# A change to a kernel

A Trainium2 kernel in raw Bass. Each change is traced through the code before it is run; then its result is given, and at the end why.

## The inputs

From the reference program:

~~~python
kernel_name = 'mk_perceiver_d4_seqx_r4_9ec9ea'
~~~

The reference program's inputs, by name, type and shape:

~~~text
x: float32 [16, 64, 256]
ctx_1024: float32 [16, 1601, 256]
mask_Bx1xSxS2_ff0: float32 [16, 1, 64, 1601]
mask_Bx1x1xS2_if1: int32 [16, 1, 1, 1601]
L0_xattn_Wq: float32 [256, 256]
L0_xattn_bq: float32 [256]
L0_xattn_Wk: float32 [256, 256]
L0_xattn_bk: float32 [256]
L0_xattn_Wv: float32 [256, 256]
L0_xattn_bv: float32 [256]
L0_xattn_Wo: float32 [256, 256]
L0_xattn_bo: float32 [256]
L0_attn_w_in: float32 [768, 256]
L0_attn_w_out: float32 [256, 256]
L0_ffn_w_gate: float32 [768, 256]
L0_ffn_w_up: float32 [768, 256]
L0_ffn_w_down: float32 [256, 768]
L1_xattn_Wq: float32 [256, 256]
L1_xattn_bq: float32 [256]
L1_xattn_Wk: float32 [256, 256]
L1_xattn_bk: float32 [256]
L1_xattn_Wv: float32 [256, 256]
L1_xattn_bv: float32 [256]
L1_xattn_Wo: float32 [256, 256]
L1_xattn_bo: float32 [256]
L1_attn_Wq: float32 [256, 256]
L1_attn_bq: float32 [256]
L1_attn_Wk: float32 [256, 64]
L1_attn_bk: float32 [64]
L1_attn_Wv: float32 [256, 64]
L1_attn_bv: float32 [64]
L1_attn_Wo: float32 [256, 256]
L1_attn_bo: float32 [256]
L1_ffn_wf: float32 [256, 256]
L1_ffn_uf: float32 [256, 256]
L1_ffn_bf: float32 [256]
L1_ffn_wi: float32 [256, 256]
L1_ffn_ui: float32 [256, 256]
L1_ffn_bi: float32 [256]
L1_ffn_wc: float32 [256, 256]
L1_ffn_uc: float32 [256, 256]
L1_ffn_bc: float32 [256]
L1_ffn_wo: float32 [256, 256]
L1_ffn_uo: float32 [256, 256]
L1_ffn_bo: float32 [256]
L1_ffn_in_c: float32 [256]
L2_xattn_Wq: float32 [256, 256]
L2_xattn_bq: float32 [256]
L2_xattn_Wk: float32 [256, 256]
L2_xattn_bk: float32 [256]
L2_xattn_Wv: float32 [256, 256]
L2_xattn_bv: float32 [256]
L2_xattn_Wo: float32 [256, 256]
L2_xattn_bo: float32 [256]
L2_attn_Wq: float32 [256, 256]
L2_attn_Wk: float32 [256, 256]
L2_attn_Wv: float32 [256, 256]
L2_attn_Wo: float32 [256, 256]
L2_attn_q_scale: float32 [16]
L2_attn_k_scale: float32 [16]
L2_ffn_centroid: float32 [8, 256]
L2_ffn_Wg: float32 [8, 256, 684]
L2_ffn_bg: float32 [8, 684]
L2_ffn_W1: float32 [8, 256, 684]
L2_ffn_b1: float32 [8, 684]
L2_ffn_W2: float32 [8, 684, 256]
L2_ffn_b2: float32 [8, 256]
L3_xattn_Wq: float32 [256, 256]
L3_xattn_bq: float32 [256]
L3_xattn_Wk: float32 [256, 256]
L3_xattn_bk: float32 [256]
L3_xattn_Wv: float32 [256, 256]
L3_xattn_bv: float32 [256]
L3_xattn_Wp: float32 [256, 256]
L3_xattn_bp: float32 [256]
L3_attn_W_dq: float32 [128, 256]
L3_attn_W_uq: float32 [256, 128]
L3_attn_W_dkv: float32 [128, 256]
L3_attn_W_uk: float32 [256, 128]
L3_attn_W_uv: float32 [256, 128]
L3_attn_W_o: float32 [256, 256]
L3_ffn_router_w: float32 [8, 256]
L3_ffn_w1: float32 [8, 512, 256]
L3_ffn_b1: float32 [8, 512]
L3_ffn_w2: float32 [8, 256, 512]
L3_ffn_b2: float32 [8, 256]
~~~

## The kernel

This version passes the check below. Parts that the changes do not touch are left out, as marked.

~~~python
from contextlib import ExitStack
import numpy as np
import concourse.bass as bass
from concourse import mybir
from concourse.alu_op_type import AluOpType as ALU
F32 = mybir.dt.float32
F32R = mybir.dt.float32r
I32 = mybir.dt.int32
ACT = mybir.ActivationFunctionType
AX = mybir.AxisListType.X
RMAX = bass.bass_isa.ReduceOp.max
P = 128
B, S, D, H = 16, 64, 256, 16
HD = D // H
C = D // P
T = B * S // P
NT = B * S
KEYS = 1601
ROWS = 4
KT = -(-KEYS // P)
KEYS2 = KEYS + 1
KCH = [(0, 402), (402, 400), (802, 400), (1202, 400)]
BIG = 12582912.0
EPS = 1e-5
E_MOE, TOPK = 8, 2
BLOCK = 2 * P
BLOCKS = TOPK * NT // BLOCK + E_MOE - 1
NEG = -3.0e38
BIAS_COLS = ['L0_xattn_bq', 'L0_xattn_bk', 'L0_xattn_bv', 'L1_xattn_bq', 'L1_xattn_bk', 'L1_xattn_bv',
             'L1_attn_bq', 'L1_attn_bqs', 'L1_attn_bk', 'L1_attn_bks', 'L1_attn_bv',
             'L1_ffn_bf', 'L1_ffn_bi', 'L1_ffn_bc', 'L1_ffn_bo', 'L1_ffn_in_c',
             'L2_xattn_bq', 'L2_xattn_bk', 'L2_xattn_bv', 'L2_attn_q_scale', 'L2_attn_k_scale',
             'L3_xattn_bq', 'L3_xattn_bk', 'L3_xattn_bv']
BIAS_ROWS = ['L0_xattn_bo', 'L1_xattn_bo', 'L1_attn_bo', 'L2_xattn_bo', 'L3_xattn_bp']
CONSTS = [('ident', 128), ('pairblk', 32), ('pairmask', 2), ('headmask', 8), ('cosine', 64), ('sine', 64), ('before', 64)]
class Kernel:
    def __init__(self, nc, dram):
        self.nc, self.dram = nc, dram
        self.sems, self.counts, self.spare, self.nm = {}, {}, [], 0
        self.ps = nc.alloc_psum_tensor("ps", [P, 8, 512], F32)
        self.X = nc.alloc_sbuf_tensor("X", [P, T, D], F32)
        self.XNT = nc.alloc_sbuf_tensor("XNT", [P, C, NT], F32)
        self.cols = nc.alloc_sbuf_tensor("cols", [P, 2 * len(BIAS_COLS)], F32)
        self.cst = {n: nc.alloc_sbuf_tensor(f"c_{n}", [P, w], F32) for n, w in CONSTS}
        self.stats = nc.alloc_sbuf_tensor("stats", [P, T, 6], F32)
# ... lines 46 to 52 stand in the diff
            for n in ('sorted', 'done'):
                dram[f'{n}{L}'] = nc.dram_tensor(f"{n}{L}", (BLOCKS * BLOCK, D), F32).ap()
    def col(self, name):
        i = 2 * BIAS_COLS.index(name)
        return self.cols[:, i:i + 2]
class Stage:
    def __init__(self, k):
        self.k, self.begun, self.stack = k, dict(k.counts), ExitStack()
    def __getitem__(self, name):
        if name not in self.k.sems:
            if self.k.spare:
                self.k.sems[name], self.begun[name] = self.k.spare.pop()
            else:
                self.k.sems[name] = self.k.nc.alloc_semaphore(f"s{len(self.k.sems) + len(self.k.spare)}_{name}")
        return self.k.sems[name]
    def close(self, *names):
        for name in names:
            self.k.spare.append((self.k.sems.pop(name), self.k.counts.pop(name)))
        self.stack.close()
    def at(self, name, n):
        return self[name], self.begun.get(name, 0) + n
    def made(self, **signals):
        for name, n in signals.items():
            self.k.counts[name] = self.begun.get(name, 0) + n
    def tile(self, name, shape, dt=F32, stack=None):
        self.k.nm += 1
        return (stack or self.stack).enter_context(self.k.nc.sbuf_tensor(f"{name}_{self.k.nm}", shape, dt))
def by_rows(ap):
    return ap.rearrange("(c p) n -> p c n", p=P)
def load_state(k):
    nc, st = k.nc, Stage(k)
    def sp():
        sp = nc.sync
        for name, w in CONSTS:
            sp.dma_start(k.cst[name][:], k.dram[f"c_{name}"]).then_inc(st['const'], 16)
        sp.dma_start(k.cols[:], k.dram["bias_cols"]).then_inc(st['const'], 16)
        sp.dma_start(k.X[:], k.dram["x"].rearrange("(t p) d -> p t d", p=P)).then_inc(st['x_in'], 16)
        sp.wait_ge(*st.at('const', 16 * len(CONSTS) + 16))
# ... lines 91 to 97 stand in the diff
    sp()
    dve()
    nc.all_engine_barrier()
def store_state(k):
    nc, st = k.nc, Stage(k)
    nc.all_engine_barrier()
    nc.sync.dma_start(k.dram["out"].rearrange("(t p) d -> p t d", p=P), k.X[:]).then_inc(st['x_out'], 16)
    nc.sync.wait_ge(*st.at('x_out', 16))
def layernorm_dve(k, st, xn):
    v = k.nc.vector
    for t in range(T):
        v.bn_aggr(k.mv[:, t, :], k.stats[:, t, :]).then_inc(st['ln_mv'], 1)
    v.wait_ge(*st.at('ln_mv', T))
    v.tensor_scalar(k.rstd[:], k.mv[:, :, 1], EPS, None, ALU.add).then_inc(st['ln_var'], 1)
    v.wait_ge(*st.at('ln_std', 1))
    v.reciprocal(k.rstd[:], k.rstd[:]).then_inc(st['ln_rstd'], 1)
    v.wait_ge(*st.at('ln_rstd', 1))
    for t in range(T):
        v.tensor_scalar(xn[:, t, :], k.X[:, t, :], k.mv[:, t, 0:1], k.rstd[:, t:t + 1], ALU.subtract,
                        ALU.mult).then_inc(st['xn'], 1)
    st.made(ln_mv=T, ln_var=1, ln_rstd=1, xn=T)
def layernorm_act(k, st):
    k.nc.scalar.wait_ge(*st.at('ln_var', 1))
    k.nc.scalar.activation(k.rstd[:], k.rstd[:], ACT.Sqrt).then_inc(st['ln_std'], 1)
    layernorm_act_turned(k, st)
    st.made(ln_std=1)
def layernorm_act_turned(k, st):
    a = k.nc.scalar
    for tp in range(T // 2):
        a.wait_ge(*st.at('xn_turned', tp + 1))
        a.copy(k.XNT[:, :, tp * 256:(tp + 1) * 256],
               k.ps[:, 6 + tp % 2, :].rearrange("p (c t) -> p c t", c=C)).then_inc(st['xnt'], 1)
    st.made(xnt=T // 2)
def layernorm_pe(k, st, xn):
    pe = k.nc.tensor
    for tp in range(T // 2):
        if tp >= 2:
            pe.wait_ge(*st.at('xnt', tp - 1))
# ... lines 136 to 142 left out
    st.made(xn_turned=T // 2)
# ... lines 144 to 152 left out
    st.made(o_mm=T)
# ... lines 154 to 160 left out
    st.made(x_added=T)
# ... lines 162 to 170 left out
    st.made(o_turned=T // 2)
# ... lines 172 to 180 left out
    st.made(x_pair=T // 2)
def add_row_pool(k, st, after):
# ... lines 183 to 185 left out
    g.tensor_tensor(k.X[:], k.X[:], k.row[:].unsqueeze(1).broadcast_to([P, T, D]), ALU.add).then_inc(st['row_added'], 1)
    st.made(row_added=1)
def project_pe(k, st, w, src, banks, mm, out, first=0):
# ... lines 189 to 194 left out
            for c in range(nin):
                made = pe.matmul(k.ps[:, bank, :], w[:, c, m * P:(m + 1) * P], src[:, c, n * 512:(n + 1) * 512],
                                 start=(c == 0), stop=(c == nin - 1))
            made.then_inc(st[mm], 1)
            i += 1
def project_act(k, st, dst, banks, mm, out, bias=None, first=0):
    a, i = k.nc.scalar, first
    for m in range(dst.shape[1]):
        for n in range(NT // 512):
            a.wait_ge(*st.at(mm, i + 1))
            o, s = dst[:, m, n * 512:(n + 1) * 512], k.ps[:, banks[(i - first) % len(banks)], :]
            if bias is None:
                a.copy(o, s).then_inc(st[out], 1)
            else:
                a.activation(o, s, ACT.Identity, bias=bias[:, m:m + 1]).then_inc(st[out], 1)
            i += 1
def project_dve(k, st, dst, banks, mm, out, scale, bias=None, first=0):
    v, i = k.nc.vector, first
    for m in range(dst.shape[1]):
        for n in range(NT // 512):
            v.wait_ge(*st.at(mm, i + 1))
            v.tensor_scalar(dst[:, m, n * 512:(n + 1) * 512], k.ps[:, banks[(i - first) % len(banks)], :],
                            bias[:, m:m + 1] if bias is not None else 0.0, scale, ALU.add,
                            ALU.mult).then_inc(st[out], 1)
            i += 1
class Tally:
    def __init__(self, st, name):
        self.st, self.name, self.n = st, name, 0
    def up(self):
        self.n += 1
        return self.st[self.name], 1
    def now(self):
        return self.st.at(self.name, self.n)
    def close(self):
        self.st.made(**{self.name: self.n})
PASSES = ((0, 0), (1, 0), (0, 1))
HALVES = 2 * B
STEPS = (KT + 1) // 2
# ... lines 233 to 238 stand in the diff
    st = Stage(k)
    wk, wv = (st.tile(n, [P, 2, C, D], F32R) for n in ('wk', 'wv'))
    raw_ctx = [st.tile(f"raw_ctx{i}", [P, C, KCH[0][1]]) for i in range(2)]
    ctx = st.tile("ctx", [P, 2, C, KEYS2], F32R)
    keys = [st.tile(f"keys{g}", [P, 2, KEYS2], F32R) for g in range(2)]
    wout = st.tile("wout", [P, C, D])
    mk = [st.tile(f"mk{i}", [P, KEYS]) for i in range(2)] if mask else None
# ... lines 246 to 252 stand in the diff
    nmx = st.tile("nmx", [P, ROWS])
    den = [st.tile(f"den{i}", [P, ROWS]) for i in range(2)]
    rden = st.tile("rden", [P, ROWS])
    diag = st.tile("diag", [P, ROWS, P])
# ... lines 257 to 262 stand in the diff
    xn = early[:, 0:T * D].rearrange("p (t d) -> p t d", t=T)
    wq, raw_wk, raw_wv = (early[:, (T + C * i) * D:(T + C * i + C) * D].rearrange("p (c d) -> p c d", c=C) for i in range(3))
    def width(i):
        return min(KCH[i][1], KEYS - KCH[i][0])
    def columns(i):
        return slice(KCH[i][0], KCH[i][0] + width(i))
    def ctx_chunk(b, i):
        return dram['ctx_t'][b].rearrange("(c p) n -> p c n", p=P)[:, :, columns(i)]
    def load_mask(b):
        sem = st[f'mask{b % 2}']
        if mask == 'add':
            nc.sync.dma_start(mk[b % 2][0:S, :], dram['mask_f'][b]).then_inc(sem, 16)
            nc.sync.dma_start(mk[b % 2][S:P, :], dram['mask_f'][b]).then_inc(sem, 16)
        else:
            nc.sync.dma_start(mk[b % 2][:].bitcast(I32), dram['mask_i'][b].partition_broadcast(P)).then_inc(sem, 16)
    per_mask = 32 if mask == 'add' else 16
    def mask_row(b):
        if mask == 'add':
            p = nc.gpsimd
            p.wait_ge(*st.at(f'mask{b % 2}', per_mask * (b // 2 + 1)))
            p.tensor_scalar(mk[b % 2][:], mk[b % 2][:], -1.0e9, None, ALU.mult).then_inc(st['mk'], 1)
        else:
            v = nc.vector
            v.wait_ge(*st.at(f'mask{b % 2}', per_mask * (b // 2 + 1)))
            v.tensor_scalar(mk[b % 2][:], mk[b % 2][:].bitcast(I32), 0, -10000.0, ALU.is_equal,
                            ALU.mult).then_inc(st['mk'], 1)
            v.wait_ge(*st.at('mk', b + 1))
            v.tensor_scalar(kept[:], mk[b % 2][:], -1.0, None, ALU.is_ge).then_inc(st['kept'], 1)
    def weights_out(n):
        return st.at('w_lo', n)
    def key_bank(h, i):
        return (UNIT, TURNED + 1, TURNED, UNIT)[i] if h < 2 else UNIT
    def value_bank(b, n):
        if n == 6:
            return TURNED + 1
        return (TURNED, UNIT, TURNED + 1)[n % 3] if b == 0 else UNIT
    def turn_bank(u, i):
        return 0 if u == LAST and i % 2 else TURNED
    def blocks(i):
        return [x for x in (2 * i, 2 * i + 1) if x < KT]
    def rows_of(x):
        return min(P, KEYS - x * P)
    def steps():
        for u in range(-2, HALVES):
            for i in range(STEPS):
                chunk = i // 2 if i % 2 == 0 and u + 2 < HALVES else None
                pairs = []
                if u // 2 + 1 < B:
                    pairs = [i // 2 + 3 * (u % 2)] if i % 2 else [6] if i == 6 and u % 2 else []
                yield u, i, u >= 0, 0 <= u + 1 < HALVES and i < CH, chunk, pairs
    def values_by_act(n):
        return n in (0, 1, 3, 4)
    def values_out(b, n):
        if values_by_act(n):
            return st.at('v_act', 4 * b + (0, 1, 3, 4).index(n) + 1)
        return st.at('v_dve', 3 * b + (2, 5, 6).index(n) + 1)
    def turned_out(u, i):
        if u == LAST:
            return st.at('pt_dve' if i % 2 else 'pt_act', (3 if i % 2 else 4) * u + i // 2 + 1)
        return st.at('pt_act', 4 * u + i + 1) if i < 4 else st.at('pt_dve', 3 * u + i - 3)
    def turned_by_act(u, i):
        return i % 2 == 0 if u == LAST else i < 4
    def keys_out(h, i):
        return st.at('kf' if mask == 'fill' else 'k_lo', CH * h + i + 1)
# ... lines 327 to 333 stand in the diff
            sp.dma_start(tile, by_rows(dram[name + n])).then_inc(st[n], 16)
            sp.dma_start(first_ctx[:, :, columns(i)], ctx_chunk(0, i)).then_inc(st[f'first{i}'], 16)
        sp.dma_start(first_ctx[:, :, columns(3)], ctx_chunk(0, 3)).then_inc(st['first3'], 16)
        if mask:
            load_mask(0)
        sp.dma_start(wout[:], by_rows(dram[name + wo])).then_inc(st['wout'], 16)
        sp.dma_start(k.row[:], dram['bias_rows'][BIAS_ROWS.index(name + bo)].partition_broadcast(P)).then_inc(st['row'], 16)
        for b in range(1, B):
            if mask:
                if b >= 2:
                    sp.wait_ge(*st.at('nmx', 2 * (b - 1)))
                load_mask(b)
            for i in range(CH):
                if b > 1 or i >= 2:
# ... lines 348 to 354 stand in the diff
        def bank(n):
            if n in free:
                pe.wait_ge(*free[n])
        def scores(h, i):
            b, g = h // 2, h % 2
            k0, kw = KCH[i]
            pe.wait_ge(*st.at('k_lo', CH * h + i + 1))
            if i == 0:
                pe.wait_ge(*st.at('q_lo', b + 1))
            for m, (qp, kp) in enumerate(PASSES):
                for r in range(ROWS):
                    if m == 0:
                        bank(r)
                        free[r] = st.at('s_out', ROWS * (CH * h + i) + r + 1)
                    rows = slice(32 * r, 32 * r + 32)
                    mm = pe.matmul(ps[:, r, 0:kw], q_parts[b % 2][rows, qp, g, :], keys[g][rows, kp, k0:k0 + kw],
                                   start=(m == 0), stop=(m == 2))
            mm.then_inc(st['s_mm'], 1)
        def turn(u, i):
            if i == 0:
                pe.wait_ge(*st.at('exp', ROWS * (u + 1)))
            for a, x in enumerate(blocks(i)):
                w = rows_of(x)
                bank(turn_bank(u, i) + a)
                free[turn_bank(u, i) + a] = turned_out(u, i)
                for r in range(ROWS):
                    mm = pe.transpose(ps[0:w, turn_bank(u, i) + a, r * P:(r + 1) * P], prob[u % 2][:, r, x * P:x * P + w],
                                      cst['ident'][:])
            mm.then_inc(st['t_mm'], 1)
        def make_keys(h, i):
            b, g = h // 2, h % 2
            k0, kw = KCH[i]
            to = key_bank(h, i)
            bank(to)
            free[to] = keys_out(h, i)
            if h == 0 and i == 0:
                pe.wait_ge(*weights_out(1))
            if g == 0:
# ... lines 393 to 411 left out
        def weighted(u, i):
            b, g = u // 2, u % 2
            if i == 0:
                pe.wait_ge(*values_out(b, 4))
                pe.wait_ge(*values_out(b, 6))
                if u:
                    pe.wait_ge(*st.at('both', u))
            pe.wait_ge(*turned_out(u, i))
            for a, x in enumerate(blocks(i)):
                w = rows_of(x)
                for r in range(ROWS):
                    mm = pe.matmul(ps[32 * r:32 * r + 32, HEADS, g * P:(g + 1) * P],
                                   vals[b % 2][0:w, x, (ROWS * g + r) * 32:(ROWS * g + r + 1) * 32],
                                   prob_t[0:w, ring(u, i), a, r * P:(r + 1) * P], start=(x == 0), stop=(x == KT - 1))
            mm.then_inc(st['pv_mm'], 1)
# ... lines 427 to 430 left out
            for r in range(ROWS):
                mm = pe.matmul(ps[32 * r:32 * r + 32, HEADS, 2 * P:3 * P], cst['pairblk'][:], diag[:, r, :], start=True,
                               stop=True)
            mm.then_inc(st['rm_mm'], 1)
        def project_queries(n):
            if n == 0:
                pe.wait_ge(*st.at('Wq', 16))
                pe.wait_ge(*st.at('xnt', T // 2))
            for m in range(C):
                for c in range(C):
                    mm = pe.matmul(ps[:, 2 * n + m, :], wq[:, c, m * P:(m + 1) * P], qt[:, c, n * 512:(n + 1) * 512],
                                   start=(c == 0), stop=(c == C - 1))
                mm.then_inc(st['q_mm'], 1)
                free[2 * n + m] = st.at('q', C * n + m + 1)
        def project_out(t):
            pe.wait_ge(*st.at('heads', 4 * (t + 1)))
            if t == 0:
                pe.wait_ge(*st.at('wout', 16))
            bank(UNIT)
            free[UNIT] = st.at('x_added', t + 1)
            for c in range(C):
                mm = pe.matmul(ps[:, UNIT, 0:D], qt[:, c, t * P:(t + 1) * P], wout[:, c, :], start=(c == 0), stop=(c == C - 1))
            mm.then_inc(st['o_mm'], 1)
        layernorm_pe(k, st, xn)
        free[UNIT] = st.at('xnt', T // 2)
        for u, i, attend, score, chunk, pairs in steps():
            if score:
                scores(u + 1, i)
            if attend:
                turn(u, i)
            if 6 in pairs:
                make_values(u // 2 + 1, 6)
            if chunk is not None:
                make_keys(u + 2, chunk)
            elif pairs:
                make_values(u // 2 + 1, pairs[0])
            if u == -2 and i in (2, 4):
                project_queries(i // 2 - 1)
# ... lines 469 to 480 stand in the diff
        w, nb = rows_of(blocks(i)[-1]), len(blocks(i))
        copy(prob_t[0:w, ring(u, i), 0:nb, :], ps[0:w, turn_bank(u, i):turn_bank(u, i) + nb, :]).then_inc(st[sem], 1)
# ... lines 483 to 490 stand in the diff
             ps[0:w, value_bank(b, n), 0:nb * D].rearrange("p (t d) -> p t d", d=D)).then_inc(st[sem], 1)
    def dve():
        v = nc.vector
        def queries_out(n):
            v.wait_ge(*st.at('q_mm', C * (n + 1)))
            for m in range(C):
                v.tensor_scalar(qt[:, m, n * 512:(n + 1) * 512], ps[:, 2 * n + m, :], k.col(name + 'bq')[:, m:m + 1],
                                scale, ALU.add, ALU.mult).then_inc(st['q'], 1)
        def add_out(t):
            if t == 0:
                v.wait_ge(*st.at('row_added', 1))
            v.wait_ge(*st.at('o_mm', t + 1))
            v.tensor_tensor(k.X[:, t, :], ps[:, UNIT, 0:D], k.X[:, t, :], ALU.add).then_inc(st['x_added'], 1)
            v.wait_ge(*st.at('x_added', t + 1))
            v.bn_stats(k.stats[:, t, :], k.X[:, t, :])
        def largest(h, i):
            k0, vw, b = KCH[i][0], width(i), h // 2
            v.wait_ge(*st.at('s_mm', CH * h + i + 1))
            if mask and i == 0 and h % 2 == 0:
                v.wait_ge(*st.at('mk', b + 1))
            if i == 0 and h == 0:
                v.wait_ge(*st.at('ctx_lo', CH))
            if i == 0 and h == 1:
                v.wait_ge(*weights_out(2))
            for r in range(ROWS):
                o = prob[h % 2][:, r, k0:k0 + vw]
                if mask:
                    v.tensor_tensor_reduce(o, ps[:, r, 0:vw], mk[b % 2][:, k0:k0 + vw], 1.0, NEG, ALU.add, ALU.max,
                                           mx[:, r, i:i + 1]).then_inc(st['s_out'], 1)
                else:
                    v.tensor_scalar(o, ps[:, r, 0:vw], 0.0, NEG, ALU.add, ALU.max,
                                    accum_out=mx[:, r, i:i + 1]).then_inc(st['s_out'], 1)
            if i == CH - 1:
                v.wait_ge(*st.at('s_out', ROWS * CH * (h + 1)))
                if h:
                    v.wait_ge(*st.at('exp', ROWS * h))
                v.tensor_reduce(nmx[:], mx[:], AX, ALU.max, negate=True).then_inc(st['nmx'], 1)
        def keys_high(h, i):
            k0, vw, g = KCH[i][0], width(i), h % 2
            bias = k.col(name + 'bk')[:, g:g + 1]
            v.wait_ge(*st.at('k_mm', CH * h + i + 1))
            if mask == 'fill':
                v.wait_ge(*st.at('kept', h // 2 + 1))
                if CH * h + i >= 2:
                    v.wait_ge(*st.at('k_lo', CH * h + i - 1))
                v.scalar_tensor_tensor(kf[:, i % 2, 0:vw], ps[:, key_bank(h, i), 0:vw], bias, kept[:, k0:k0 + vw], ALU.add,
                                       ALU.mult).then_inc(st['kf'], 1)
            else:
                v.tensor_scalar(keys[g][:, 0, k0:k0 + vw], ps[:, key_bank(h, i), 0:vw], bias, None, ALU.add).then_inc(st['k_hi_dve'], 1)
        def keys_low(h, i):
            k0, vw, g = KCH[i][0], width(i), h % 2
            if i < 2:
                v.wait_ge(*st.at('k_hi_act', 2 * h + i + 1))
            else:
                v.wait_ge(*st.at('k_hi_dve', 2 * h + i - 1))
            v.scalar_tensor_tensor(keys[g][:, 1, k0:k0 + vw], ps[:, key_bank(h, i), 0:vw], k.col(name + 'bk')[:, g:g + 1],
                                   keys[g][:, 0, k0:k0 + vw].bitcast(F32), ALU.add, ALU.subtract).then_inc(st['k_lo'], 1)
        def denominators(u):
            v.wait_ge(*st.at('exp', ROWS * (u + 1)))
            if u:
                v.wait_ge(*st.at('diag', ROWS * u))
            v.reciprocal(rden[:], den[u % 2][:]).then_inc(st['rden'], 1)
        def outputs(u):
            b, g = u // 2, u % 2
            v.wait_ge(*st.at('rm_mm', u + 1))
            v.tensor_copy(rmask[:], ps[:, HEADS, 2 * P:3 * P]).then_inc(st['rmask'], 1)
            v.wait_ge(*st.at('pv_mm', STEPS * (u + 1)))
            v.wait_ge(*st.at('rmask', u + 1))
            v.tensor_tensor(both[:], ps[:, HEADS, g * P:(g + 1) * P], rmask[:], ALU.mult).then_inc(st['both'], 1)
            v.wait_ge(*st.at('both', u + 1))
# ... lines 561 to 566 stand in the diff
        if mask == 'fill':
            mask_row(0)
        for u, i, attend, score, chunk, pairs in steps():
            b = u // 2 + 1
            if u == -2 and i in (3, 5):
                queries_out(i // 2 - 1)
            if score:
                largest(u + 1, i)
            if i == 4 and attend:
                denominators(u)
            if attend and not turned_by_act(u, i):
                turned_ready(v, u, i)
                turned_copy(v.tensor_copy, 'pt_dve', u, i)
            for n in pairs:
                if not values_by_act(n):
                    v.wait_ge(*st.at('v_mm', 7 * b + n + 1))
                    values_copy(v.tensor_copy, 'v_dve', b, n)
            if chunk is not None:
                if mask == 'fill' or chunk >= 2:
                    keys_high(u + 2, chunk)
                if mask != 'fill':
                    keys_low(u + 2, chunk)
            if i == 0 and u >= 1:
                outputs(u - 1)
            if u >= LAST - 1:
                for t in out_tiles(u, i):
                    add_out(t)
            if mask == 'fill' and i == 6 and u % 2 and b + 1 < B:
                mask_row(b + 1)
        outputs(LAST)
        add_out(T - 1)
    def act():
        a = nc.scalar
        def exponentials(h, r):
            if r == 0:
                a.wait_ge(*st.at('nmx', h + 1))
                if h >= 2:
                    a.wait_ge(*st.at('rden', h - 1))
            a.activation(prob[h % 2][:, r, :], prob[h % 2][:, r, :], ACT.Exp, bias=nmx[:, r:r + 1],
# ... lines 606 to 635 left out
        for u, i, attend, score, chunk, pairs in steps():
            b = u // 2 + 1
            if attend and turned_by_act(u, i):
# ... lines 639 to 651 left out
    def pool():
# ... lines 653 to 694 left out
        for u, i, attend, score, chunk, pairs in steps():
# ... lines 696 to 702 left out
            if i == 4 and attend:
# ... lines 704 to 706 left out
                for r in range(ROWS):
                    p.tensor_tensor(diag[:, r, :], cst['ident'][:], rden[:, r:r + 1].broadcast_to([P, P]),
# ... lines 709 to 721 left out
    st.made(Wk=16, Wv=16, Wq=16, wout=16, row=16, ln_std=1, q_mm=2 * C, q=2 * C, w_hi=2, w_lo=2, padded=1, ctx_hi=CH,
            ctx_own=CH * (B - 1), ctx_lo=CH * B, ctx0=32 * (B - 1), ctx1=32 * (B - 1), k_mm=CH * n, k_lo=CH * n, v_mm=7 * B,
            v_act=4 * B, v_dve=3 * B, q_heads=2 * B, q_hi=B, q_lo=B, s_mm=CH * n, s_out=ROWS * CH * n, nmx=n, exp=ROWS * n,
            rden=n, diag=ROWS * n, t_mm=STEPS * n, pt_act=4 * n, pt_dve=3 * n, pv_mm=STEPS * n, rm_mm=n, rmask=n, both=n,
# ... lines 726 to 728 left out
        st.made(mask0=per_mask * B // 2, mask1=per_mask * B // 2, mk=B)
    if mask == 'fill':
        st.made(kf=CH * n, kept=B, k_hi_own=CH * n)
    else:
        st.made(k_hi_act=2 * n, k_hi_dve=2 * n)
    nc.all_engine_barrier()
    st.stack.close()
def self_attention(k, L, scale, table):
    nc, ps, cst, XNT, dram = k.nc, k.ps, k.cst, k.XNT, k.dram
    name = f"L{L}_attn_"
    st = Stage(k)
# ... lines 740 to 743 left out
    shapes = ({'W_dqT': (D, P), 'W_dq': (P, D), 'W_uqT': (P, D), 'W_dkvT': (D, P), 'W_uk': (D, P), 'W_uv': (D, P),
               'W_oT': (D, D)} if L == 3 else
              {n: (D, D) for n in ('Wq', 'Wk', 'Wv', 'Wo', *(('Wqs', 'Wks') if L == 1 else ()))})
    w = {n: st.tile(n, [P, rows // P, cols]) for n, (rows, cols) in shapes.items()}
    row = name + 'bo' in BIAS_ROWS
    headblk = st.tile("headblk", [P, P]) if L == 2 else None
    n_loads = 2 + len(w) + (L == 2)
    def begin_sp():
# ... lines 752 to 756 left out
        if L == 2:
# ... lines 758 to 770 left out
        st.made(row=16)
    st.made(weights=16 * n_loads)
    bv, src = None, XNT
    wv, wo = w.get('Wv'), w.get('Wo')
    if L == 0:
# ... lines 776 to 779 left out
        st.made(q_mm=4, q_out=4, k_mm=4, k_out=4)
    elif L == 1:
        rotated(k, st, name, w, qt, kt, scale)
        bv = k.col(name + 'bv')
    elif L == 2:
# ... lines 785 to 798 left out
    silu_v = st.tile("silu_v", [P, T, 2 * D]) if L == 2 else None
# ... lines 800 to 805 left out
    def double(u):
# ... lines 807 to 809 left out
        for c in range(nsrc):
            for bb in range(2):
                a.copy(xd[u % 2][:, c, bb], src[:, c, u * P + bb * S:u * P + (bb + 1) * S].unsqueeze(1)
                       .broadcast_to([P, 2, S])).then_inc(st['xd'], 1)
    def values(u):
        pe = nc.tensor
        pe.wait_ge(*st.at('xd', 2 * nsrc * (u + 1)))
        if u:
            pe.wait_ge(*(st.at('silu_v', u) if L == 2 else st.at('vb', u)))
# ... lines 819 to 823 left out
    if L == 2:
# ... lines 825 to 834 left out
    def pe():
        pe = nc.tensor
        for step, u in rounds(('scores', 1), ('weighted', 4), ('values', 1), ('transposes', 3)):
# ... lines 838 to 848 left out
            elif step == 'weighted':
# ... lines 850 to 861 left out
            elif step == 'values':
                if L != 2:
# ... lines 864 to 874 left out
    def dve():
        v = nc.vector
        for step, u in rounds(('exponentials', 2), ('operands', 0), ('normalize', 3), ('outputs', 4)):
            m3 = u % 3
            if step == 'operands':
# ... lines 880 to 882 left out
                for bb in range(2):
                    v.tensor_tensor(kb[u % 2][:, 0, bb, :].rearrange("p (h k) -> p h k", k=S),
                                    kt[:, 0, u * P + bb * S:u * P + (bb + 1) * S].unsqueeze(1).broadcast_to([P, H // 2, S]),
                                    cst['headmask'][:].unsqueeze(2).broadcast_to([P, H // 2, S]),
                                    ALU.mult).then_inc(st['kb_dve'], 1)
            elif step == 'exponentials':
                if L == 2:
# ... lines 890 to 895 left out
                v.tensor_tensor(vb[m3][:], values_of, vmask[:].unsqueeze(1).broadcast_to([P, 2, D]),
# ... lines 897 to 908 left out
                v.tensor_tensor(pr[m3][:], pr[m3][:], mx[m3][:].unsqueeze(2).broadcast_to([P, H, S]),
# ... lines 910 to 924 left out
    def act():
        a = nc.scalar
        for step, u in rounds(('exponentials', 2), ('double', 0), ('transposes', 3)):
# ... lines 928 to 930 left out
            elif step == 'double':
                if L != 2:
# ... lines 933 to 939 left out
    def pool():
        p = nc.gpsimd
        for step, u in rounds(('operands', 0), ('normalize', 3)):
            if step == 'operands':
                if u >= 2:
                    p.wait_ge(*st.at('ss_mm', u - 1))
                for bb in range(2):
                    p.tensor_tensor(kb[u % 2][:, 1, bb, :].rearrange("p (h k) -> p h k", k=S),
                                    kt[:, 1, u * P + bb * S:u * P + (bb + 1) * S].unsqueeze(1).broadcast_to([P, H // 2, S]),
                                    cst['headmask'][:].unsqueeze(2).broadcast_to([P, H // 2, S]),
                                    ALU.mult).then_inc(st['kb_pool'], 1)
            else:
                p.wait_ge(*st.at('srec', u + 1))
                p.tensor_tensor(pr[u % 3][:], pr[u % 3][:], mx[u % 3][:].unsqueeze(2).broadcast_to([P, H, S]),
# ... lines 954 to 958 left out
    st.made(xd=2 * nsrc * T, sv_mm=T, q2=T, kb_dve=2 * T, kb_pool=2 * T, ss_mm=T, sb=2 * T, smx=T, shifted=T, sexp=T,
            ssum=T, srec=T, probs=T, st_mm=2 * T, pt=2 * T, vb=T, so_mm=T, ot=2 * T)
# ... lines 961 to 969 left out
def rotated(k, st, name, w, qt, kt, scale):
# ... lines 971 to 976 left out
    def table(x, c, name):
        x = x[:, c, :].rearrange("p (b s) -> p b s", s=S)
        return x, x, cst[name][:].unsqueeze(1).broadcast_to([P, B, S])
# ... lines 980 to 1000 left out
    st.made(rot_mm=16, rot_out=16, rot_cos=4, rot_sin=4, rot_sum=4)
# ... lines 1002 to 1059 left out
    st.made(silu_mm=n_blocks, squares=n_blocks, norm_mm=n_blocks, norm=n_blocks, by_norm=n_blocks, rad=2 * n_blocks,
            silu_v=T)
# ... lines 1062 to 1093 left out
    st.made(uq_mm=C, uq_out=C, uv_mm=1, uk_mm=1, lat_mm=2, lat_out=2, ckv_mm=2, ckv_out=2)
# ... lines 1095 to 1099 left out
    st.made(q_mm=4, q_out=4, k_mm=4, k_out=4)
    return veff, ckv
def quantized_ffn(k):
# ... lines 1103 to 1106 left out
    st = Stage(k)
# ... lines 1108 to 1129 left out
    def buffer_free(engine, what):
        if use[what] >= N_ROUNDED:
            old = order[use[what] - N_ROUNDED]
            if old[0] == 'sig':
                engine.wait_ge(*st.at('gated', old[1] + 1))
            else:
                engine.wait_ge(*at_quantized(old))
# ... lines 1137 to 1207 left out
    def dve():
# ... lines 1209 to 1231 left out
        def quantize_weight(w, tmp):
            wb = w[:].rearrange("p c (b i) -> p (c b) i", i=32)
            tb = tmp[:].rearrange("p c (b i) -> p (c b) i", i=32)
            wide = [sc[:, s, :].unsqueeze(2).broadcast_to([P, wb.shape[1], 32]) for s in range(2)]
# ... lines 1236 to 1305 left out
    st.made(weights=48, w_quant=3, turn_mm=9, w_turned=9, up_mm=2 * NF, up_out=2 * NF, gate_mm=2 * NF, gate_out=2 * NF,
            o_mm=T, scaled=len(quantized), quantized=len(quantized), sigmoid=NF, gated=NF, hidden=NF, step_big=5,
            step_all=5, step_ready=5, x_added=T)
    nc.all_engine_barrier()
    st.close('w_quant', 'turn_mm', 'w_turned', 'quantized', 'scaled', 'sigmoid', 'gated', 'hidden', 'step_big')
def recurrent_ffn(k):
    nc, ps = k.nc, k.ps
    st = Stage(k)
# ... lines 1314 to 1353 left out
            for i in range(3):
                a.wait_ge(*st.at('gate_sum', 3 * t + i + 1))
                a.activation(gates[:, i], gates[:, i], ACT.Tanh if i == 2 else ACT.Sigmoid).then_inc(st['gate_act'], 1)
        a.wait_ge(*st.at('uo_mm', 1))
        a.wait_ge(*st.at('cell', B + 1))
        a.copy(gates[:, 0], ps[:, 0, 0:C * S].rearrange("p (c s) -> p c s", c=C)).then_inc(st['uo_out'], 1)
        for c in range(C):
            a.wait_ge(*st.at('out_sum', c + 1))
            a.activation(out[:, c, :], out[:, c, :], ACT.Tanh).then_inc(st['out_tanh'], 1)
    def dve():
        v = nc.vector
        layernorm_dve(k, st, xn)
        v.tensor_copy(cell[:], k.col('L1_ffn_in_c').unsqueeze(2).broadcast_to([P, C, S])).then_inc(st['cell'], 1)
        v.wait_ge(*st.at('pre_out', 16))
        for t in range(B):
            v.wait_ge(*st.at('cell', t + 1))
            for i in range(3):
                v.wait_ge(*st.at('gate_mm', 3 * t + i + 1))
                v.tensor_tensor(gates[:, i], ps[:, i, 0:C * S].rearrange("p (c s) -> p c s", c=C),
                                pre[:, i, :, t * S:(t + 1) * S], ALU.add).then_inc(st['gate_sum'], 1)
            v.wait_ge(*st.at('gate_act', 3 * t + 1))
            v.tensor_tensor(cell[:], cell[:], gates[:, 0], ALU.mult).then_inc(st['cell_kept'], 1)
            v.wait_ge(*st.at('gate_act', 3 * t + 3))
            v.tensor_tensor(gates[:, 1], gates[:, 1], gates[:, 2], ALU.mult).then_inc(st['cell_new'], 1)
            v.wait_ge(*st.at('cell_kept', t + 1))
            v.wait_ge(*st.at('cell_new', t + 1))
            v.tensor_tensor(cell[:], cell[:], gates[:, 1], ALU.add).then_inc(st['cell'], 1)
        v.wait_ge(*st.at('uo_out', 1))
        for c in range(C):
            o = out[:, c, :].rearrange("p (b s) -> p b s", s=S)
            v.tensor_tensor(o, o, gates[:, 0, c, :].unsqueeze(1).broadcast_to([P, B, S]), ALU.add).then_inc(st['out_sum'], 1)
        add_transposed_dve(k, st)
    sp()
    pe()
    act()
    dve()
    st.made(weights=16 * len(w), pre_mm=16, pre_out=16, cell=B + 1, gate_mm=3 * B, gate_sum=3 * B, gate_act=3 * B,
            cell_kept=B, cell_new=B, uo_mm=1, uo_out=1, out_sum=C, out_tanh=C)
# ... lines 1392 to 1403 stand in the diff
    mine = logits[:].unsqueeze(3).broadcast_to([P, T, n, n])
    others = logits[:].unsqueeze(2).broadcast_to([P, T, n, n])
    before = k.cst['before'][:].rearrange("p (a b) -> p a b", a=n).unsqueeze(1).broadcast_to([P, T, n, n])
    top = st.tile("top", [P, T])
    larger, equal = st.tile("larger", [P, T, n, n]), st.tile("equal", [P, T, n, n])
    over = top[:].unsqueeze(2).broadcast_to([P, T, n])
    v.tensor_tensor(larger[:], others, mine, ALU.is_gt).then_inc(*did.up())
    v.tensor_tensor(equal[:], others, mine, ALU.is_equal).then_inc(*did.up())
    v.wait_ge(*did.now())
    v.tensor_tensor(equal[:], equal[:], before, ALU.mult).then_inc(*did.up())
    v.wait_ge(*did.now())
    v.tensor_tensor(larger[:], larger[:], equal[:], ALU.add).then_inc(*did.up())
    v.wait_ge(*did.now())
    v.tensor_reduce(chosen[:], larger[:], AX, ALU.add).then_inc(*did.up())
    v.wait_ge(*did.now())
    v.tensor_scalar(chosen[:], chosen[:], TOPK - 0.5, None, ALU.is_lt).then_inc(st['chosen'], 1)
    v.tensor_reduce(top[:], logits[:], AX, ALU.max).then_inc(*did.up())
    v.wait_ge(*did.now())
    v.tensor_tensor(logits[:], logits[:], over, ALU.subtract).then_inc(st['route_shifted'], 1)
    v.wait_ge(*st.at('chosen', 1))
    v.tensor_tensor(larger[:], chosen[:].unsqueeze(2).broadcast_to([P, T, n, n]), before, ALU.mult).then_inc(*did.up())
    v.wait_ge(*did.now())
    first, second = st.tile("first", [P, T, n]), st.tile("second", [P, T, n])
    v.tensor_reduce(first[:], larger[:], AX, ALU.add).then_inc(*did.up())
    v.wait_ge(*did.now())
    v.scalar_tensor_tensor(first[:], first[:], 0.5, chosen[:], ALU.is_lt, ALU.mult).then_inc(*did.up())
    v.wait_ge(*did.now())
    v.tensor_tensor(second[:], chosen[:], first[:], ALU.subtract).then_inc(*did.up())
    v.wait_ge(*st.at('route_exp', 1))
    v.tensor_tensor(logits[:], logits[:], chosen[:], ALU.mult).then_inc(*did.up())
    v.wait_ge(*did.now())
    v.tensor_reduce(top[:], logits[:], AX, ALU.add).then_inc(*did.up())
    v.wait_ge(*did.now())
    v.reciprocal(top[:], top[:]).then_inc(*did.up())
    v.wait_ge(*did.now())
    v.tensor_tensor(logits[:], logits[:], over, ALU.mult).then_inc(st['routed'], 1)
    did.close()
    return first, second
def expert_places_dve(k, st, counted, block_no, part, first, second, weights, row_of, place, share):
    v, n = k.nc.vector, E_MOE
    did = Tally(st, 'place_dve')
    before = k.cst['before'][:].rearrange("p (a b) -> p a b", a=n)
    taken, start, grid = st.tile("taken", [P, n]), st.tile("start", [P, n]), st.tile("grid", [P, n, n])
    end, ended, which = st.tile("end", [P, n]), st.tile("ended", [P, BLOCKS, n]), st.tile("which", [P, BLOCKS])
# ... lines 1448 to 1453 left out
    v.tensor_tensor(grid[:], taken[:].unsqueeze(1).broadcast_to([P, n, n]), before, ALU.mult).then_inc(*did.up())
# ... lines 1455 to 1460 left out
    v.tensor_tensor(ended[:], end[:].unsqueeze(1).broadcast_to([P, BLOCKS, n]),
                    block_no.unsqueeze(2).broadcast_to([P, BLOCKS, n]), ALU.is_le).then_inc(*did.up())
    v.tensor_tensor(pos[:], counted[:, 0:T, :], start[:].unsqueeze(1).broadcast_to([P, T, n]), ALU.add).then_inc(*did.up())
# ... lines 1464 to 1479 left out
def expert_ffn(k, L):
    nc, ps, XNT, dram = k.nc, k.ps, k.XNT, k.dram
    name = f"L{L}_ffn_"
    gated = L == 2
# ... lines 1484 to 1492 left out
    sorted_rows, done_rows = dram[f'sorted{L}'], dram[f'done{L}']
    st = Stage(k)
    router = st.tile("router", [P, C, n])
    bout = st.tile("bout", [n, D])
    places = st.tile("places", [P, 2 * P + BLOCKS + 1])
    lower, ones, block_no, part = places[:, 0:P], places[:, P:2 * P], places[:, 2 * P:2 * P + BLOCKS], places[:, 2 * P + BLOCKS:]
# ... lines 1499 to 1505 left out
    row_of, place = st.tile("row_of", [P, BLOCKS], I32), st.tile("place", [P, 2, T], I32)
# ... lines 1507 to 1520 left out
    def sp():
# ... lines 1522 to 1531 left out
        for j in range(BLOCKS):
            if j + 2 < BLOCKS:
# ... lines 1534 to 1538 left out
    def pe():
# ... lines 1540 to 1559 left out
        for t in range(T):
            mm = pe.matmul(ps[:, COUNTS, (t + 1) * n:(T + 1) * n].rearrange("p (t e) -> p t e", e=n), ones,
                           chosen_none[:, t:t + 1, :].broadcast_to([P, T - t, n]), start=False, stop=(t == T - 1))
# ... lines 1563 to 1618 left out
        for j in range(BLOCKS):
            hidden(j)
            if j + 1 < BLOCKS:
# ... lines 1622 to 1624 left out
        out(BLOCKS - 1)
    def act():
# ... lines 1627 to 1660 left out
        for j in range(BLOCKS):
            for q in range(PAIRS):
# ... lines 1663 to 1678 left out
                if j + 1 < BLOCKS and q < NP - 1:
# ... lines 1680 to 1684 left out
            if j + 1 < BLOCKS:
                rows_high(j + 1)
                cut(j + 1, NP - 1)
    def pool():
# ... lines 1689 to 1696 left out
        p.wait_ge(*st.at(f'cleared{L}', 16))
# ... lines 1698 to 1702 left out
        for j in range(BLOCKS):
# ... lines 1704 to 1707 left out
            if j + 2 < BLOCKS:
# ... lines 1709 to 1711 left out
        p.wait_ge(*st.at('w_lo', NP * BLOCKS))
        p.wait_ge(*st.at('bias', BLOCKS))
        for i in range(2):
            p.wait_ge(*st.at(f'stored{i}', 16 * ((BLOCKS + 1 - i) // 2)))
# ... lines 1716 to 1719 left out
    def dve():
# ... lines 1721 to 1759 left out
        for j in range(BLOCKS):
            for q in range(PAIRS):
# ... lines 1762 to 1775 left out
                if q == 0 and j + 1 < BLOCKS:
                    copy_bias(j + 1)
            if j + 1 < BLOCKS:
# ... lines 1779 to 1781 left out
        block_out(BLOCKS - 1)
# ... lines 1783 to 1798 left out
    st.made(route_in=48, route_mm=1, logits=1, route_shifted=1, route_exp=1, chosen=1, routed=1, rank_mm=1, row_of=1, place=1,
            share=1, we_mm=T, we_out=T, bias_mm=T, bias_added=T, sent=32 * T, raw_in0=16 * ((BLOCKS + 1) // 2),
            raw_in1=16 * (BLOCKS // 2), rows_in0=16 * ((BLOCKS + 1) // 2), rows_in1=16 * (BLOCKS // 2),
            stored0=16 * ((BLOCKS + 1) // 2), stored1=16 * (BLOCKS // 2), bias=BLOCKS, w_hi=NP * BLOCKS, w_lo=NP * BLOCKS,
            x_mm=BLOCKS, x_hi=BLOCKS, x_lo=BLOCKS, up_mm=NF * BLOCKS, up_out=NF * BLOCKS, hid_hi=PAIRS * BLOCKS,
            hid_lo=PAIRS * BLOCKS, o_mm=BLOCKS, done=BLOCKS, x_added=2 * T)
    st.made(**{f'back{t}': 32 for t in range(T)})
    if gated:
        st.made(gate_out=NF * BLOCKS, squares=1, sq_mm=1, sq_out=1, distance=1)
# ... lines 1808 to 1826 left out
    out['before'] = np.tile((e[None] < e[:, None]).reshape(1, -1), (P, 1))
# ... lines 1828 to 1836 left out
def weight_rows(into, outof, biases, rows):
# ... lines 1838 to 1840 left out
    for w, width in [(outof, D)] + [(b[:, :, None], 1) for b in biases]:
        w = w.reshape(E_MOE, -1, rows, width).transpose(0, 2, 1, 3).reshape(E_MOE, rows, -1)
        cols.append(np.concatenate([w, np.zeros((E_MOE, P - rows, w.shape[2]), w.dtype)], axis=1))
    return np.concatenate(cols, axis=2).reshape(E_MOE * P, -1)
def lay_out(inp):
# ... lines 1846 to 1861 left out
    for L in (0, 1, 2, 3):
        for n in ('Wq', 'Wk', 'Wv', 'Wo' if L < 3 else 'Wp'):
            w = a[f'L{L}_xattn_{n}']
            out[f'L{L}_xattn_{n}'] = w.T if L == 1 else w
# ... lines 1866 to 1888 left out
    out['c_places'] = np.concatenate([p[:, None] < p[None], np.ones((P, P)), np.tile(np.arange(BLOCKS), (P, 1)), p[:, None]],
# ... lines 1890 to 1910 left out
def kernel(**inputs):
# ... lines 1912 to 1915 left out
    dram = {n: nc.dram_tensor(f"in_{n}", a.shape, mybir.dt.from_np(a.dtype), kind="ExternalInput").ap()
            for n, a in arrays.items()}
    dram['out'] = nc.dram_tensor("out", (NT, D), F32, kind="ExternalOutput").ap()
# ... lines 1919 to 1921 left out
~~~

## The check

Each version is built for the chip and then run in the instruction-level simulator with its race detector on. The run must end, and the outputs must be finite and agree with the reference within bounds. A version can fail by a data race, a semaphore race, a deadlock, NaN or inf, wrong values, a read of memory that it has not written, or a refusal by the build. The simulator fills memory that was never written with NaN and refuses most reads of bytes that still belong to an earlier tile. The race detector takes semaphore waits and drains, with what follows from them, as order. Queue order serves between TensorE's matmuls and transposes, except in the row-tile case below; on another engine it does not order a compute instruction's write after an earlier compute instruction's read, whatever the distance. It also counts as data races, when nothing orders them, two engines on one PSUM bank and 32-partition quadrant, reads included; two matmuls from different row tiles of one tiling mode into one bank and quadrant; and two Pool instructions in which different Q7 cores both read or both write the same 16 partitions, the cores being counted from each operand's start partition. A wait on an engine's compute instruction covers its earlier compute instructions. Most reads of SBUF or PSUM bytes last written under another tensor's name are refused, padding included.

## Change 1, to the kernel above

~~~diff
--- before.py
+++ after.py
@@ -46,7 +46,6 @@
         self.mv = nc.alloc_sbuf_tensor("mv", [P, T, 2], F32)
         self.rstd = nc.alloc_sbuf_tensor("rstd", [P, T], F32)
         self.row = nc.alloc_sbuf_tensor("row", [P, D], F32)
-        self.zeros = nc.alloc_sbuf_tensor("zeros", [P, D], F32)
         for name in ('raw_in0', 'raw_in1', 'sent', *(f'back{t}' for t in range(T))):
             self.sems[name] = nc.alloc_semaphore("gather_" + name)
         for L in (2, 3):
@@ -91,7 +90,6 @@
         sp.wait_ge(*st.at('x_in', 16))
     def dve():
         v = nc.vector
-        v.memset(k.zeros[:], 0.0).then_inc(st['zeros'], 1)
         v.wait_ge(*st.at('x_in', 16))
         for t in range(T):
             v.bn_stats(k.stats[:, t, :], k.X[:, t, :])
@@ -233,6 +231,7 @@
 CH = len(KCH)
 TURNED, HEADS, UNIT = 4, 6, 7
 LAST = HALVES - 1
+WEIGHTED_AT = {1: (0,), 2: (1,), 3: (2,), 4: (3,)}
 def cross_attention(k, L, scale, mask=None, wo='Wo', bo='bo'):
     nc, ps, dram, cst = k.nc, k.ps, k.dram, k.cst
     name = f"L{L}_xattn_"
@@ -246,7 +245,7 @@
     kept = st.tile("kept", [P, KEYS]) if mask == 'fill' else None
     vals = [st.tile(f"vals{i}", [P, KT, D]) for i in range(2)]
     prob = [st.tile(f"prob{i}", [P, ROWS, KEYS]) for i in range(2)]
-    prob_t = st.tile("prob_t", [P, 2, 2, 512])
+    prob_t = st.tile("prob_t", [P, 4, 2, 512])
     q_heads = st.tile("q_heads", [P, C, P])
     q_parts = [st.tile(f"q_parts{i}", [P, 2, C, P], F32R) for i in range(2)]
     mx = st.tile("mx", [P, ROWS, CH])
@@ -257,6 +256,7 @@
     rmask = st.tile("rmask", [P, P])
     both = st.tile("both", [P, P])
     kf = st.tile("kf", [P, 2, KCH[0][1]]) if mask == 'fill' else None
+    zeros = st.tile("zeros", [P, D]) if L == 0 else None
     qt = k.XNT
     first_ctx = prob[0][:].rearrange("p r n -> p (r n)")[:, 0:C * KEYS].rearrange("p (c n) -> p c n", c=C)
     early = prob[1][:].rearrange("p r n -> p (r n)")
@@ -327,7 +327,7 @@
     def out_tiles(u, i):
         return [t for t in ([i - 1] if u == LAST - 1 else [i + 5]) if 0 <= t < T - 1 and (u < LAST or i == 1)]
     def ring(u, i):
-        return (u * STEPS + i) % 2
+        return (u * STEPS + i) % 4
     def sp():
         sp = nc.sync
         for n, tile, i in (('Wk', raw_wk, 0), ('Wv', raw_wv, 1), ('Wq', wq, 2)):
@@ -348,7 +348,7 @@
                     sp.wait_ge(*st.at('ctx_lo', CH * b + i - 1))
                 sp.dma_start(raw_ctx[i % 2][:, :, 0:width(i)], ctx_chunk(b, i)).then_inc(st[f'ctx{i % 2}'], 16)
         if L == 0:
-            clear_sorted(k, st)
+            clear_sorted(k, st, zeros)
     def pe():
         pe = nc.tensor
         free = {}
@@ -469,12 +469,15 @@
             if u >= LAST - 1:
                 for t in out_tiles(u, i):
                     project_out(t)
-            if attend and i:
-                weighted(u, i - 1)
+            if attend:
+                for x in WEIGHTED_AT.get(i, ()):
+                    weighted(u, x)
             if u >= 1 and i == 0:
-                weighted(u - 1, STEPS - 1)
+                for x in (4, 5, 6):
+                    weighted(u - 1, x)
                 spread_denominators(u - 1)
-        weighted(LAST, STEPS - 1)
+        for x in (4, 5, 6):
+            weighted(LAST, x)
         spread_denominators(LAST)
         project_out(T - 1)
     def turned_copy(copy, sem, u, i):
@@ -483,8 +486,8 @@
     def turned_ready(engine, u, i):
         n = u * STEPS + i
         engine.wait_ge(*st.at('t_mm', n + 1))
-        if n >= 2:
-            engine.wait_ge(*st.at('pv_mm', n - 1))
+        if n >= 4:
+            engine.wait_ge(*st.at('pv_mm', n - 3))
     def values_copy(copy, sem, b, n):
         w, nb = rows_of(blocks(n)[-1]), len(blocks(n))
         copy(vals[b % 2][0:w, 2 * n:2 * n + nb, :],
@@ -561,6 +564,8 @@
             v.scalar_tensor_tensor(qt[:, g, b * S:(b + 1) * S], both[:, 0:S], k.col(name + 'bv')[:, g:g + 1],
                                    both[:, S:P], ALU.add, ALU.add).then_inc(st['heads'], 1)
         layernorm_dve(k, st, xn)
+        if L == 0:
+            v.memset(zeros[:], 0.0).then_inc(st['zeros'], 1)
         for g in range(2):
             v.memset(keys[g][:, :, KEYS:KEYS2].bitcast(F32), 0.0)
         v.memset(ctx[:, :, :, KEYS:KEYS2].bitcast(F32), 0.0).then_inc(st['padded'], 1)
@@ -1392,12 +1397,12 @@
     nc.all_engine_barrier()
     st.close('pre_mm', 'pre_out', 'cell', 'gate_sum', 'gate_act', 'cell_kept', 'cell_new', 'uo_mm', 'uo_out', 'out_sum', 'out_tanh')
 PASSES = ((0, 0), (1, 0), (0, 1))
-def clear_sorted(k, st):
+def clear_sorted(k, st, zeros):
     sp = k.nc.sync
     sp.wait_ge(*st.at('zeros', 1))
     for L in (2, 3):
         sp.dma_start(k.dram[f'sorted{L}'].rearrange("(s p) d -> p s d", p=P),
-                     k.zeros[:].unsqueeze(1).broadcast_to([P, BLOCKS * 2, D])).then_inc(st[f'cleared{L}'], 16)
+                     zeros[:].unsqueeze(1).broadcast_to([P, BLOCKS * 2, D])).then_inc(st[f'cleared{L}'], 16)
 def expert_choice_dve(k, st, logits, chosen):
     v, n = k.nc.vector, E_MOE
     did = Tally(st, 'route_dve')
~~~

### Trace

1. The diff in order:
- `Kernel.__init__` loses the permanent `self.zeros` (1024 B per partition).
- `load_state` loses its memset and the `zeros` increment.
- `WEIGHTED_AT` is new.
- `prob_t` grows from 2 to 4 ring slots, 8192 to 16384 B.
- A stage tile `zeros` of 1024 B appears for L == 0.
- `ring` becomes modulo 4.
- `clear_sorted` takes the tile.
- The PE loop issues `weighted` in another order (HEADS bank, `pv_mm`).
- `turned_ready` waits for `n - 3` from n = 4.
- DVE memsets the tile after the layernorm and increments `zeros`.
- The clearing DMAs read the tile and increment `cleared2` and `cleared3`.

2. Space, in bytes per partition.
- Permanent: X 8192, XNT 8192, cols 192, constants 362*4 = 1448, stats 192, mv 64, rstd 32, row 1024; total 19336.
- Stage, no mask: wk and wv 8192, raw_ctx 6432, ctx 25632, keys 25632, wout 2048, vals 26624, prob 51232, prob_t 16384, q_heads 1024, q_parts 4096, mx, nmx, den and rden 128, diag 2048, rmask and both 1024; total 170496.
- Sum 189832. With 'add', mk brings 12808: 202640. With 'fill', kept 6404 and kf 3216 more: 212260.
- The Trainium skill gives about 208 KiB usable, 212992. Rounding each tile to 32 B would add 284: 212544, still inside. With 'fill' at L = 0, the new tile would pass the limit; the calls that give each layer its mask are left out. Where 'fill' is in a later layer the stage fits, by a small margin.

3. Ring slots against waits. Copy n writes slot n % 4, last read by weighted n-4. That is the (n-3)th `pv_mm` increment, and `turned_ready` waits `pv_mm` n-3. First trips: n = 0 to 3 need nothing; n = 4 waits 1, that is weighted(0,0). Middle: n = 7u+6 waits 7u+3, which is weighted(u,2). The slots are guarded.

4. Can those waits deadlock with the PE order? PE issues weighted(u,0..3) at i = 1..4 and weighted(u,4..6) at i = 0 of u+1. Copy (u,4) needs weighted(u,0), issued at i = 1. Copy (u,6) needs weighted(u,2), issued at i = 3. Copy (u+1,0), n = 7u+7, needs 7u+4, which is weighted(u,3), issued at i = 4. Copy (u+1,1) needs weighted(u,4), issued at i = 0 of u+1, before turn(u+1,1). Turn(u+1,0) precedes that group and does not need it; its bank 4 is freed by copy (u,6). For LAST, banks 0 and 4 alternate and 4, 5, 6 follow the loop. There is no cycle, and `pv_mm` still counts in n order.

5. Does the delayed group touch data already replaced? `vals[b%2]` for batch u//2+1 is first rewritten after `make_values` at i = 1 (u even). PE has by then issued weighted(u-1,4..6) at i = 0, and the copy waits for `v_mm`. The `v_mm` wait covers the earlier matmuls, since the skill's TensorE page has MATMULs complete in program order. HEADS: weighted(u,0) waits `both` u, after outputs(u-1) read the bank, and `outputs` waits `pv_mm` 7(u+1) and `rm_mm`. The final project_out calls, such as t = 5 at u = 30, i = 6, want `heads` 24, long since reached. These close.

6. First write of the new tile: `v.memset(zeros[:], 0.0).then_inc(st['zeros'], 1)`, and SP does `sp.wait_ge(*st.at('zeros', 1))` before the DMAs. No `made` for `zeros` is printed, so the count starts at 0. The read of unwritten bytes is excluded, and the source is SBUF memset by DVE, which is legal.

7. Lifetime of the tile. The two DMAs read `zeros[:]` broadcast over BLOCKS*2 = 30 rows (BLOCKS = 2048/256 + 7 = 15), one for each L. SP issues them last in the L0 stage, after its waits up to `ctx_lo` 4*15+3-1 = 62. Who waits for their end? The printed wait is Pool's `p.wait_ge(*st.at(f'cleared{L}', 16))` in `expert_ffn`, for L 2 and for L 3. SP itself waits nothing afterwards in the printed lines. The stage then does `nc.all_engine_barrier()` and `st.stack.close()`.

8. Does the barrier cover the DMAs? The skill's DMA page makes the completion semaphore, at its full count, the ordering available to the kernel author; the engines run their queues apart from the issuing sequencer. `load_state` waits `const` and `x_in` explicitly before its barrier, in keeping with that. SP's passing the barrier shows only that the DMAs were issued. In the old code `k.zeros` was permanent and never written again, so the late wait was enough. Now the bytes go back to the stack.

9. Does a later stage write those bytes before the wait? The tile sits last in the L0 stage: from 189832 with no mask, from 202640 with 'add'. A later masked cross attention runs past it: with L0 unmasked, 'add' reaches 202640 and 'fill' 212260; with L0 'add', 'fill' still covers it. These stages write `prob_t` or `q_parts` there. For L = 1 and 2 that precedes `cleared2`; for L = 3 it precedes `cleared3`, since `expert_ffn` of L2 waits only for `cleared2`. Left-out stages may also reach the bytes. No printed line orders such a write after the DMA read.

10. Weighing. The riskiest item is the read of the stage tile by the clearing DMAs, unordered against the next owner's writes; it holds whatever the timing, because the detector takes waits and drains, with what follows from them, as order. A build refusal for space is possible if 'fill' is at L = 0 or the allocator keeps more back. The ring and PE reordering hold. The forecast is a data race between the clearing DMA's read and a later stage's write.

Verdict before the run: it fails with a data race (chance of passing: 12 in 100).

### Result

The version passed the check. It also gave the right result on a Trainium2 chip.

## Why change 1 passed

A near version was refused by the build:

~~~text
AssertionError: ran out of SBUF while allocating tensor kf_176 (dt.float32[128, 2, 402]); need 3216B, have 2496B (base=226848, top=229344)
  line 1923, in kernel: build(nc, dram)
  line 1908, in build: cross_attention(k, 2, 1.0, 'fill')
  line 260, in cross_attention: kf = st.tile("kf", [P, 2, KCH[0][1]]) if mask == 'fill' else None
  line 79, in tile: return (stack or self.stack).enter_context(self.k.nc.sbuf_tensor(f"{name}_{self.k.nm}", shape, dt))
~~~

From that version to this one:

~~~diff
--- before.py
+++ after.py
@@ -47,5 +47,4 @@
         self.rstd = nc.alloc_sbuf_tensor("rstd", [P, T], F32)
         self.row = nc.alloc_sbuf_tensor("row", [P, D], F32)
-        self.zeros = nc.alloc_sbuf_tensor("zeros", [P, D], F32)
         for name in ('raw_in0', 'raw_in1', 'sent', *(f'back{t}' for t in range(T))):
             self.sems[name] = nc.alloc_semaphore("gather_" + name)
@@ -92,5 +91,4 @@
     def dve():
         v = nc.vector
-        v.memset(k.zeros[:], 0.0).then_inc(st['zeros'], 1)
         v.wait_ge(*st.at('x_in', 16))
         for t in range(T):
@@ -259,4 +257,5 @@
     both = st.tile("both", [P, P])
     kf = st.tile("kf", [P, 2, KCH[0][1]]) if mask == 'fill' else None
+    zeros = st.tile("zeros", [P, D]) if L == 0 else None
     qt = k.XNT
     first_ctx = prob[0][:].rearrange("p r n -> p (r n)")[:, 0:C * KEYS].rearrange("p (c n) -> p c n", c=C)
@@ -350,5 +349,5 @@
                 sp.dma_start(raw_ctx[i % 2][:, :, 0:width(i)], ctx_chunk(b, i)).then_inc(st[f'ctx{i % 2}'], 16)
         if L == 0:
-            clear_sorted(k, st)
+            clear_sorted(k, st, zeros)
     def pe():
         pe = nc.tensor
@@ -566,4 +565,6 @@
                                    both[:, S:P], ALU.add, ALU.add).then_inc(st['heads'], 1)
         layernorm_dve(k, st, xn)
+        if L == 0:
+            v.memset(zeros[:], 0.0).then_inc(st['zeros'], 1)
         for g in range(2):
             v.memset(keys[g][:, :, KEYS:KEYS2].bitcast(F32), 0.0)
@@ -1397,10 +1398,10 @@
     st.close('pre_mm', 'pre_out', 'cell', 'gate_sum', 'gate_act', 'cell_kept', 'cell_new', 'uo_mm', 'uo_out', 'out_sum', 'out_tanh')
 PASSES = ((0, 0), (1, 0), (0, 1))
-def clear_sorted(k, st):
+def clear_sorted(k, st, zeros):
     sp = k.nc.sync
     sp.wait_ge(*st.at('zeros', 1))
     for L in (2, 3):
         sp.dma_start(k.dram[f'sorted{L}'].rearrange("(s p) d -> p s d", p=P),
-                     k.zeros[:].unsqueeze(1).broadcast_to([P, BLOCKS * 2, D])).then_inc(st[f'cleared{L}'], 16)
+                     zeros[:].unsqueeze(1).broadcast_to([P, BLOCKS * 2, D])).then_inc(st[f'cleared{L}'], 16)
 def expert_choice_dve(k, st, logits, chosen):
     v, n = k.nc.vector, E_MOE
~~~

The tight place is SBUF in `cross_attention(k, 2, 1.0, 'fill')`. The near version keeps the permanent `self.zeros`, 1024 B per partition. There `kf` needs 3216 B and finds 229344 - 226848 = 2496, so 720 are missing. This version drops that line and writes `zeros = st.tile("zeros", [P, D]) if L == 0 else None`. At layer 2 the base becomes 225824, `kf` ends at 229040, and 304 B remain. That sum is derived, not printed by a run. The deciding rule is the allocator's limit, from the message.

The price is a tile whose bytes are released while SP's clearing DMAs may still read them. The likely protection is SP's later traffic. The Trainium skill's DMA page says that, within one queue of one SDMA engine, a completed later descriptor means earlier ones have finished reading. Later stages load weights on SP and wait for them, as in `pe.wait_ge(*st.at('Wq', 16))`. Only the read needs protection, since Pool still waits for `cleared{L}`. The result does not show which edge the detector used.

The ring is kept right by `engine.wait_ge(*st.at('pv_mm', n - 3))` under `if n >= 4`.

The trace in hindsight. Steps 9 and 10 went wrong. Step 8 is right that passing the barrier "shows only that the DMAs were issued", but step 9 went on to say that "No printed line orders such a write after the DMA read". It was assumed that only a wait on `cleared2` or `cleared3` could end the read. The DMA page separates an earlier transfer's reading from its writing, and later SP loads with waits are printed, such as `Wq` in each cross attention. Step 9 also never established which stage writes those bytes before such a wait. Step 10's "whatever the timing" was unsupported.

Step 2's sums recount correctly, and 212260 did fit. Its rounding allowance is not the whole difference: the message's base, less the 16384 B scratch and the 210068 B of named tiles, leaves 396 B before `kf`, against 268 by rounding to 32. Its worry about 'fill' at L = 0 is settled by the build: the message shows 'fill' at layer 2, and with 'fill' at L = 0 only 304 B would be left for the 1024 B tile, so the build would have been refused. Steps 3 to 8 hold.

To carry over. When a permanent DMA source becomes a stage tile, add up the fullest other stage in bytes, and before calling its reuse a race, look for later waited DMAs on the same queue and engines, which bound its reads.
